# Rebalancing the MoE expert combine between VectorE, ScalarE and GpSimd, with new semaphore counts

A Trainium2 kernel in raw Bass, reviewed for correctness before it was run.

## The reference

~~~python
import numpy as np
import jax
import jax.numpy as jnp
def _softmax(x, axis=-1):
    return jax.nn.softmax(x, axis=axis)
def _gelu(x):
    return jax.nn.gelu(x, approximate=True)
def _silu(x):
    return jax.nn.silu(x)
def _sigmoid(x):
    return jax.nn.sigmoid(x)
def _layernorm(x, axis=-1, eps=1e-05):
    m = jnp.mean(x, axis=axis, keepdims=True)
    v = jnp.var(x, axis=axis, keepdims=True)
    return (x - m) / jnp.sqrt(v + eps)
def _scatter_add(tgt, idx, src, axis=0):
    return tgt.at[idx].add(src)
def _segment_sum(src, seg, n):
    return jax.ops.segment_sum(src, seg, n)
kernel_name = 'mk_macaron_d1_jaxref_r8_b98d78'
def setup_inputs(seed: int=0):
    np.random.seed(seed)
    _w = jnp.asarray
    def _L0_attn_setup():
        import jax, jax.numpy as jnp
        import numpy as np
        B, N, D = (2, 256, 128)
        H = 16
        HD = D // H
        NEG = -1e+30
        key = jax.random.key(seed)
        ks = jax.random.split(key, 6)
        s = 0.02
        return {'x': jax.random.normal(ks[0], (B, N, D), dtype=jnp.float32), 'Wq': jax.random.normal(ks[1], (D, D), dtype=jnp.float32) * s, 'Wk': jax.random.normal(ks[2], (D, D), dtype=jnp.float32) * s, 'Wv': jax.random.normal(ks[3], (D, D), dtype=jnp.float32) * s, 'Wo': jax.random.normal(ks[4], (D, D), dtype=jnp.float32) * s, 'Wf': jax.random.normal(ks[5], (D, H), dtype=jnp.float32) * s}
    _L0_attn_in = _L0_attn_setup()
    def _L0_ffn_setup():
        import jax, jax.numpy as jnp
        import numpy as np
        TOP_K = 2
        key = jax.random.key(seed)
        k1, k2, k3 = jax.random.split(key, 3)
        B, S, H, E = (4, 256, 128, 8)
        hidden_states = jax.random.normal(k1, (B, S, H), dtype=jnp.float32)
        Wg = jax.random.normal(k2, (H, E), dtype=jnp.float32) * H ** (-0.5)
        We = jax.random.normal(k3, (E, H, H), dtype=jnp.float32) * H ** (-0.5)
        be = jnp.zeros((E, H), dtype=jnp.float32)
        return {'hidden_states': hidden_states, 'Wg': Wg, 'We': We, 'be': be}
    _L0_ffn_in = _L0_ffn_setup()
    _d = {'L0_attn_x': _L0_attn_in['x'], 'L0_attn_Wq': _L0_attn_in['Wq'], 'L0_attn_Wk': _L0_attn_in['Wk'], 'L0_attn_Wv': _L0_attn_in['Wv'], 'L0_attn_Wo': _L0_attn_in['Wo'], 'L0_attn_Wf': _L0_attn_in['Wf'], 'L0_ffn_Wg': _L0_ffn_in['Wg'], 'L0_ffn_We': _L0_ffn_in['We'], 'L0_ffn_be': _L0_ffn_in['be']}
    _x0 = _d['L0_attn_x']
    _d['L0_attn_x'] = jax.random.normal(jax.random.fold_in(jax.random.key(seed), 1), (16, 256, 128), dtype=_x0.dtype)
    del _x0
    return _d
def reference(L0_attn_x, L0_attn_Wq, L0_attn_Wk, L0_attn_Wv, L0_attn_Wo, L0_attn_Wf, L0_ffn_Wg, L0_ffn_We, L0_ffn_be):
    def _L0_attn_ref(x, Wq, Wk, Wv, Wo, Wf):
        import jax, jax.numpy as jnp
        import numpy as np
        B, N, D = (2, 256, 128)
        H = 16
        HD = D // H
        NEG = -1e+30
        b, n, d = x.shape
        h, hd = (H, HD)
        scale = hd ** (-0.5)
        q = (x @ Wq).reshape(b, n, h, hd).transpose(0, 2, 1, 3)
        k = (x @ Wk).reshape(b, n, h, hd).transpose(0, 2, 1, 3)
        v = (x @ Wv).reshape(b, n, h, hd).transpose(0, 2, 1, 3)
        log_f = jax.nn.log_sigmoid(x @ Wf).transpose(0, 2, 1)
        c = jnp.cumsum(log_f, axis=-1)
        scores = jnp.einsum('bhid,bhjd->bhij', q, k) * scale
        scores = scores + c[..., :, None] - c[..., None, :]
        causal = jnp.tril(jnp.ones((n, n), dtype=bool))
        scores = jnp.where(causal, scores, NEG)
        attn = jax.nn.softmax(scores, axis=-1)
        out = jnp.einsum('bhij,bhjd->bhid', attn, v)
        out = out.transpose(0, 2, 1, 3).reshape(b, n, d)
        return out @ Wo
    def _L0_ffn_ref(hidden_states, Wg, We, be):
        import jax, jax.numpy as jnp
        import numpy as np
        TOP_K = 2
        B, S, H = hidden_states.shape
        T = B * S
        x = hidden_states.reshape(T, H)
        probs = jax.nn.softmax(x @ Wg, axis=-1)
        top_vals, top_idx = jax.lax.top_k(probs, TOP_K)
        gates = top_vals / jnp.sum(top_vals, axis=-1, keepdims=True)
        expert_out = jnp.einsum('th,ehd->etd', x, We) + be[:, None, :]
        tok = jnp.arange(T)[:, None]
        sel = expert_out[top_idx, tok, :]
        out = jnp.sum(gates[..., None] * sel, axis=1)
        return out.reshape(B, S, H)
    x = L0_attn_x
    x = x + 0.5 * _L0_ffn_ref(_layernorm(x, axis=-1), L0_ffn_Wg, L0_ffn_We, L0_ffn_be)
    x = x + _L0_attn_ref(_layernorm(x, axis=-1), L0_attn_Wq, L0_attn_Wk, L0_attn_Wv, L0_attn_Wo, L0_attn_Wf)
    x = x + 0.5 * _L0_ffn_ref(_layernorm(x, axis=-1), L0_ffn_Wg, L0_ffn_We, L0_ffn_be)
    return x
_drawn_inputs = setup_inputs
def setup_inputs(seed=0):
    import zlib
    import numpy as np
    out = dict(_drawn_inputs(seed))
    spreads = {'L0_ffn_be': (0.0, 0.1)}
    factors = {'L0_attn_Wq': 8.0, 'L0_attn_Wk': 8.0, 'L0_attn_Wf': 7.049}
    for name, (base, spread) in spreads.items():
        noise = np.random.default_rng([zlib.crc32(name.encode()), seed]).standard_normal(out[name].shape)
        drawn = base * np.exp(spread * noise) if base else spread * noise
        out[name] = jnp.asarray(drawn.astype(out[name].dtype))
    for name, factor in factors.items():
        out[name] = (out[name] * factor).astype(out[name].dtype)
    return out
~~~

## The kernel before

This version passed the check below.

Parts that the change does not touch are left out, as marked.

~~~python
import concourse.bass as bass
from concourse import mybir
from contextlib import ExitStack
FP32 = mybir.dt.float32
FP32R = mybir.dt.float32r
BF16 = mybir.dt.bfloat16
U32 = mybir.dt.uint32
ALU = mybir.AluOpType
ACT = mybir.ActivationFunctionType
AX = mybir.AxisListType
P = 128
EPS = 1e-5
BANK = 512
def at_least(eng, sem, value):
    if isinstance(value, int) and value <= 0:
        return
    eng.wait_ge(sem, value)
def wait_apart(eng, sem, value, counted):
    eng.wait_ge(sem, value)
    eng.sem_inc(counted, 1)
def run_steps(eng, step, first, last, body, unroll, after=None):
    lo, hi = body
    for i in range(first, lo):
        step(i, i)
        if after is not None:
            after(i)
    with eng.Fori(0, (hi - lo) // unroll) as k:
# ... lines 28 to 31 left out
def run_layers(eng, moe1, attention, moe2, groups, seqs, after=None):
    def moe_steps(part, first, last, after=None):
        run_steps(eng, lambda i, s: [part(i, s, k) for k in range(4)], first, last, (2, groups - 2), 2, after)
    def beside(order, i_attention, moe, i_moe):
        for at, which in enumerate(order):
            done = order[:at].count(which)
            if which == "a":
                attention(i_attention, i_attention, done)
            else:
                moe(i_moe, i_moe, done)
    moe_steps(moe1, -2, groups - 2, after)
    beside("amamammaaa", -2, moe1, groups - 2)
    beside("amamammaaa", -1, moe1, groups - 1)
    run_steps(eng, lambda i, s: [attention(i, s, k) for k in range(6)], 0, seqs - 1, (2, 2 + (seqs - 5) // 3 * 3), 3)
    beside("amaamamaam", seqs - 1, moe2, -2)
    beside("amaamamaam", seqs, moe2, -1)
    beside("aaaamamamm", seqs + 1, moe2, 0)
    moe_steps(moe2, 1, groups)
def constants(nc, ctx, w, c):
    sem = lambda name: ctx.enter_context(nc.semaphore(name))
# ... lines 52 to 54 left out
    E, D = c["E"], P
# ... lines 56 to 79 left out
    def split_high(act):
        nc.scalar.preload_act_table_set("natural_log_exp_and_others")
        act.wait_ge(experts_in, 16 * 2)
        nc.scalar.activation(c["we_hi"][:, :], c["we"][:, :, :].rearrange("p e d -> p (e d)"), ACT.Copy).then_inc(split_hi, 1)
        nc.scalar.activation(c["wg_hi"][:, :], c["wg"][:, :], ACT.Copy).then_inc(split_hi, 1)
    def split_low(dve):
        dve.wait_ge(split_hi, 2)
        nc.vector.tensor_tensor(c["wg_lo"][:, :], c["wg"][:, :], c["wg_hi"][:, :].bitcast(FP32), ALU.subtract)
        nc.vector.tensor_tensor(c["we_lo"][:, :], c["we"][:, :, :].rearrange("p e d -> p (e d)"),
                                c["we_hi"][:, :].bitcast(FP32), ALU.subtract).then_inc(weights_split, 1)
        dve.wait_ge(pool_made, 2)
    def split_bias(dve):
        dve.wait_ge(bias_in, 16 * 12)
        nc.vector.tensor_copy(c["bias_split"][:, :], c["bias"][:, :]).then_inc(bias_hi, 1)
        dve.wait_ge(bias_hi, 1)
        nc.vector.tensor_tensor(c["bias_split"][64:96, :], c["bias"][64:96, :],
                                c["bias_split"][64:96, :].bitcast(FP32), ALU.subtract).then_inc(bias_hi, 1)
    return dict(load_weights=load_weights, load_rest=load_rest, make=make, split_high=split_high,
                split_low=split_low, split_bias=split_bias, filled=filled, small_in=small_in,
                weights_split=weights_split, bias_hi=bias_hi)
def moe_tiles(nc, ctx, E, Q, D):
    sb = lambda name, shape, dt: ctx.enter_context(nc.sbuf_tensor("m_" + name, shape, dt))
    stats = sb("stats", [P, Q, 6], FP32)
    moments = sb("moments", [P, 2, Q, 2], FP32)
    var_eps = sb("var_eps", [P, 2, Q], FP32)
    rstd = sb("rstd", [P, 2, Q], FP32)
    neg_mean = sb("neg_mean", [P, 2, Q], FP32)
    shift = sb("shift", [P, 2, Q], FP32)
    xn = sb("xn", [P, Q, D], FP32)
    xt_hi = sb("xt_hi", [P, 2, Q * P], FP32R)
    xt_lo = sb("xt_lo", [P, 2, Q * P], FP32R)
    best = sb("best", [P, Q, 8], FP32)
    best_no = sb("best_no", [P, Q, 8], U32)
    gap = sb("gap", [P, Q], FP32)
    egap = sb("egap", [P, Q], FP32)
    denom = sb("denom", [P, Q], FP32)
    g12 = sb("g12", [P, 2, Q], FP32)
    hot = sb("hot", [P, 2, Q, E], FP32)
    gates = sb("gates", [P, 2, Q, E], FP32)
    gates3 = sb("gates3", [P, 3, Q * E], FP32R)
    gates_t = sb("gates_t", [3 * Q * E, P], FP32R)
    scaled = sb("scaled", [P, 2, 4, D], FP32)
    pair = sb("pair", [P, 2, 2, D], FP32)
    upper = sb("upper", [P, 2, D], FP32)
    lower = sb("lower", [P, 2, 4, D], FP32)
    return (stats, moments, var_eps, rstd, neg_mean, shift, xn, xt_hi, xt_lo,
            best, best_no, gap, egap, denom, g12, hot,
            gates, gates3, gates_t, scaled, pair, upper, lower)
def moe_layer(nc, ctx, c, made, tiles, banks, x_all, tag, x_dram=None, out_dram=None, before=None):
    E, Q, G = c["E"], 4, x_all.shape[1] // 4
    D = P
    sem = lambda name: ctx.enter_context(nc.semaphore(tag + name))
    (stats, moments, var_eps, rstd, neg_mean, shift, xn, xt_hi, xt_lo,
     best, best_no, gap, egap, denom, g12, hot,
     gates, gates3, gates_t, scaled, pair, upper, lower) = tiles
    y_low = [banks[0], banks[2]]
    y_high = [banks[1], banks[3]]
    gate_bank = banks[4]
    gates_t_view = gate_bank[0:3 * Q * E, P:2 * P]
    xt_bank = bias_bank = banks[5]
    logits = gate_bank[:, 0:Q * E].rearrange("p (q e) -> p q e", e=E)
    x_in = sem("x_in")
    stat_done, mom_done, eps_done = sem("stat_done"), sem("mom_done"), sem("eps_done")
    rstd_done, shift_done, xn_done = sem("rstd_done"), sem("shift_done"), sem("xn_done")
    xt_ready, hi_ready, lo_ready = sem("xt_ready"), sem("hi_ready"), sem("lo_ready")
    logits_ready, chain = sem("logits_ready"), sem("gate_chain")
    no_ready, egap_ready = sem("no_ready"), sem("egap_ready")
    gates_ready, gates_t_ready, gates_t_copied = sem("gates_ready"), sem("gates_t_ready"), sem("gates_t_copied")
    bias_ready, bias_added = sem("bias_ready"), sem("bias_added")
    y_ready, high_used = sem("y_ready"), sem("high_used")
    low_chain, pair_done, upper_done, upper_used = sem("low_chain"), sem("pair_done"), sem("upper_done"), sem("upper_used")
    stored, waited = sem("stored"), sem("waited")
    neg_done, pool_waited = sem("neg_done"), sem("pool_waited")
    CH = 8
    def load_group(sp, g):
        at_least(sp, x_in, g * 16)
        sp.dma_start(x_all[:, bass.ds(g * Q, Q), :],
                     x_dram[bass.ds(g * (Q * P), Q * P), :].rearrange("(q p) d -> p q d", p=P)).then_inc(x_in, 16)
    def store(sp):
        with sp.Fori(0, G) as g:
            sp.wait_ge(upper_used, g * Q + Q)
            sp.dma_start(out_dram[bass.ds(g * (Q * P), Q * P), :].rearrange("(q p) d -> p q d", p=P),
                         x_all[:, bass.ds(g * Q, Q), :]).then_inc(stored, 16)
        sp.wait_ge(stored, 16 * G)
    def gpsimd(pool):
        def add_upper(i, q):
            t = i * Q + q
            pool.wait_ge(high_used, t + 1)
            nc.gpsimd.tensor_tensor(pair[:, q % 2], scaled[:, q % 2, 0:2], scaled[:, q % 2, 2:4],
                                    ALU.add).then_inc(pair_done, 1)
            pool.wait_ge(pair_done, t + 1)
            at_least(pool, upper_used, t - 1)
            nc.gpsimd.tensor_tensor(upper[:, q % 2], pair[:, q % 2, 0], pair[:, q % 2, 1],
                                    ALU.add).then_inc(upper_done, 1)
        def rstd_of(n, b):
            wait_apart(pool, mom_done, n, pool_waited)
            nc.gpsimd.tensor_scalar(var_eps[:, b], moments[:, b, :, 1], EPS, None, ALU.add).then_inc(eps_done, 1)
            nc.gpsimd.tensor_scalar(neg_mean[:, b], moments[:, b, :, 0], -1.0, None, ALU.mult).then_inc(neg_done, 1)
            pool.wait_ge(eps_done, n)
            nc.gpsimd.tensor_tensor(rstd[:, b], var_eps[:, b], c["minus_half"][:, 0:Q],
                                    ALU.pow).then_inc(rstd_done, 1)
            pool.wait_ge(neg_done, n)
            pool.wait_ge(rstd_done, n)
            nc.gpsimd.tensor_tensor(shift[:, b], neg_mean[:, b], rstd[:, b], ALU.mult).then_inc(shift_done, 1)
        def part(i, s, q):
            N, B, b, n = s + 2 < G, 0 <= s, s % 2, i + 3
            if B:
                add_upper(i, q)
            if q == 0 and N and not (x_dram is not None and s == -1):
                rstd_of(n, b)
            if q == 0 and x_dram is not None and s == -2:
                rstd_of(2, 1)
        return part
    def scalar(act):
        def experts(i, s, q):
            t = i * Q + q
            act.wait_ge(y_ready, t + 1)
            at_least(act, pair_done, t - 1)
            for j in range(4):
                last = nc.scalar.activation(scaled[:, q % 2, j], y_high[q % 2][:, j * D:(j + 1) * D], ACT.Copy,
                                            scale=gates[:, s % 2, q, 4 + j:5 + j])
            last.then_inc(high_used, 1)
        def exp_gap(i):
            act.wait_ge(chain, (i + 1) * CH + 2)
            nc.scalar.activation(egap[:, :], gap[:, :], ACT.Exp).then_inc(egap_ready, 1)
        def part(i, s, q):
            b, n = s % 2, i + 3
            N, A, B = s + 2 < G, -1 <= s and s + 1 < G, 0 <= s
            if q == 0 and B:
                act.wait_ge(gates_t_ready, i + 1)
                nc.scalar.activation(gates_t[:, :], gates_t_view, ACT.Copy).then_inc(gates_t_copied, 1)
            if q == 3 and N:
                act.wait_ge(xt_ready, n)
                nc.scalar.activation(xt_hi[:, b], xt_bank[:, :], ACT.Copy).then_inc(hi_ready, 1)
            if B:
                experts(i, s, q)
            if q == 1 and A and s >= 0:
                exp_gap(i)
            if q == 1 and N:
                act.wait_ge(shift_done, n)
                for k in range(Q):
                    last = nc.scalar.activation(xn[:, k], x_all[:, bass.ds((i + 2) * Q + k, 1), :].rearrange("p a d -> p (a d)"),
                                                ACT.Identity, scale=rstd[:, b, k:k + 1], bias=shift[:, b, k:k + 1])
                last.then_inc(xn_done, 1)
            if q == 1 and A and s < 0:
                exp_gap(i)
        return part
    def vector(dve):
        tile = lambda t: x_all[:, bass.ds(t, 1), :].rearrange("p a d -> p (a d)")
        by_rank = hot[:, :, :, :].rearrange("p r q e -> p (q e) r")
        every = c["expert_no"][:, :].unsqueeze(1).unsqueeze(1).broadcast_to([P, 2, Q, E])
        def expert(i, s, q, j):
            t = i * Q + q
            if j == 0:
                dve.wait_ge(y_ready, t + 1)
            else:
                dve.wait_ge(low_chain, t * 4 + j)
            nc.vector.scalar_tensor_tensor(out=lower[:, q % 2, j], in0=y_low[q % 2][:, j * D:(j + 1) * D],
                                           scalar=gates[:, s % 2, q, j:j + 1],
                                           in1=tile(t) if j == 0 else lower[:, q % 2, j - 1],
                                           op0=ALU.mult, op1=ALU.add).then_inc(low_chain, 1)
        def finish(t, q):
            dve.wait_ge(upper_done, t + 1)
            dve.wait_ge(low_chain, t * 4 + 4)
            nc.vector.tensor_tensor(tile(t), lower[:, q % 2, 3], upper[:, q % 2], ALU.add).then_inc(upper_used, 1)
        def after_link(n, k):
            dve.wait_ge(chain, (n - 1) * CH + k)
        def first_groups():
            for g in range(2):
                dve.wait_ge(x_in, (g + 1) * 16)
                for k in range(Q):
                    last = nc.vector.bn_stats(stats[:, k], tile(g * Q + k))
                last.then_inc(stat_done, 1)
                dve.wait_ge(stat_done, g + 1)
                for k in range(Q):
                    last = nc.vector.bn_aggr(moments[:, g, k], stats[:, k])
                last.then_inc(mom_done, 1)
                dve.wait_ge(mom_done, g + 1)
        def part(i, s, q):
            N, A, B = s + 2 < G, -1 <= s and s + 1 < G, 0 <= s
            a, b, m, n = (s + 1) % 2, s % 2, i + 3, i + 2
            flat = gates[:, a].rearrange("p q e -> p (q e)")
            early = x_dram is not None and s < 0
            if early and s == -2 and q == 0:
                first_groups()
                made["split_low"](dve)
            if early and s == -1 and q == 0:
                made["split_bias"](dve)
            if q == 0 and N and not early:
                if x_dram is not None:
                    dve.wait_ge(x_in, m * 16)
                else:
                    dve.wait_ge(before["x_done"], 2 * m)
                for k in range(Q):
                    last = nc.vector.bn_stats(stats[:, k], tile((i + 2) * Q + k))
                last.then_inc(stat_done, 1)
            if q == 0 and B:
                dve.wait_ge(bias_ready, i + 1)
                xg = x_all[:, bass.ds(i * Q, Q), :].rearrange("p q d -> p (q d)")
                nc.vector.tensor_tensor(xg, xg, bias_bank[:, :], ALU.add).then_inc(bias_added, 1)
            if q == 0 and N and not early:
                wait_apart(dve, stat_done, m, waited)
                for k in range(Q):
                    last = nc.vector.bn_aggr(moments[:, b, k], stats[:, k])
                last.then_inc(mom_done, 1)
            if B:
                if q == 0:
                    dve.wait_ge(bias_added, i + 1)
                expert(i, s, q, 0)
            if q == 1 and A:
                wait_apart(dve, logits_ready, n, waited)
                for k in range(Q):
                    last = nc.vector.max(best[:, k], logits[:, k])
                last.then_inc(chain, 1)
            if q == 2 and A:
                dve.wait_ge(no_ready, n)
                nc.vector.tensor_tensor(hot[:, :, :, :], every, best_no[:, :, 0:2].rearrange("p q r -> p r q").unsqueeze(3)
                                        .broadcast_to([P, 2, Q, E]), ALU.is_equal)
                dve.wait_ge(egap_ready, n)
                nc.vector.tensor_scalar(denom[:, :], egap[:, :], 2.0, 2.0, ALU.mult, ALU.add).then_inc(chain, 1)
            if q == 3 and A:
                after_link(n, 6)
                nc.vector.tensor_reduce(gates[:, a].rearrange("p q e -> p (q e)"), by_rank, AX.X, ALU.add).then_inc(chain, 1)
                with nc.allow_low_precision(reason="first of the two parts of the gates; the rest follows"):
                    nc.vector.tensor_reduce(gates3[:, 0:3:2], by_rank.unsqueeze(1).broadcast_to([P, 2, Q * E, 2]),
                                            AX.X, ALU.add).then_inc(chain, 1)
            if B:
                expert(i, s, q, 1)
            if q == 1 and A:
                after_link(n, 1)
                nc.vector.tensor_tensor(gap[:, :], best[:, :, 1], best[:, :, 0], ALU.subtract).then_inc(chain, 1)
                for k in range(Q):
                    last = nc.vector.max_index(best_no[:, k], best[:, k], logits[:, k])
                last.then_inc(no_ready, 1)
            if q == 2 and A:
                after_link(n, 3)
                nc.vector.reciprocal(g12[:, 0], denom[:, :]).then_inc(chain, 1)
            if B:
                expert(i, s, q, 2)
            if q == 3 and A:
                after_link(n, 8)
                nc.vector.tensor_tensor(gates3[:, 1], flat, gates3[:, 0].bitcast(FP32), ALU.subtract).then_inc(gates_ready, 1)
            if q == 3 and N:
                dve.wait_ge(hi_ready, m)
                nc.vector.tensor_tensor(xt_lo[:, b], xt_bank[:, :], xt_hi[:, b].bitcast(FP32), ALU.subtract).then_inc(lo_ready, 1)
            if B and not (s == 0 and q == 0):
                finish(i * Q + q - 1, (q - 1) % 2)
            if q == 2 and A:
                after_link(n, 4)
                nc.vector.tensor_tensor(g12[:, 1], egap[:, :], g12[:, 0], ALU.mult).then_inc(chain, 1)
            if B:
                expert(i, s, q, 3)
            if q == 2 and A:
                after_link(n, 5)
                nc.vector.tensor_tensor(hot[:, :, :, :], hot[:, :, :, :],
                                        g12[:, :, :].unsqueeze(3).broadcast_to([P, 2, Q, E]), ALU.mult).then_inc(chain, 1)
            if q == 3 and s == G - 1:
                finish(G * Q - 1, 1)
        return part
    def tensor(pe):
        def experts(i, s, q):
            t = i * Q + q
            b = s % 2
            at_least(pe, low_chain, (t - 1) * 4)
            at_least(pe, high_used, t - 1)
            hi, lo = xt_hi[:, b, q * P:(q + 1) * P], xt_lo[:, b, q * P:(q + 1) * P]
            H = 4 * D
            for k, (x_part, w_part) in enumerate(((hi, c["we_hi"]), (hi, c["we_lo"]), (lo, c["we_hi"]))):
                nc.tensor.matmul(y_low[q % 2][:, :], x_part, w_part[:, 0:H], start=k == 0, stop=k == 2)
                last = nc.tensor.matmul(y_high[q % 2][:, :], x_part, w_part[:, H:2 * H], start=k == 0, stop=k == 2)
            last.then_inc(y_ready, 1)
        def part(i, s, q):
            a, n = (s + 1) % 2, i + 2
            N, A, B = s + 2 < G, -1 <= s and s + 1 < G, 0 <= s
            if s == -1 and q == 0 and x_dram is not None:
                pe.wait_ge(made["weights_split"], 1)
            if s == -2 and q == 3 and x_dram is not None:
                pe.wait_ge(made["filled"], 2)
            if s == 0 and q == 0 and x_dram is None:
                pe.wait_ge(before["attn_done"], 4 * G - 1)
                pe.wait_ge(before["wt_exp"], 2 * G * 12)
            if B:
                experts(i, s, q)
            if q == 0 and B:
                pe.wait_ge(gates_ready, i + 1)
                nc.tensor.transpose(gates_t_view, gates3[:, :, :].rearrange("p k n -> p (k n)").bitcast(FP32),
                                    c["ident"][:, :]).then_inc(gates_t_ready, 1)
                pe.wait_ge(gates_t_copied, i + 1)
                if A:
                    pe.wait_ge(lo_ready, n)
                if s == 0 and x_dram is not None:
                    pe.wait_ge(made["bias_hi"], 2)
                nc.tensor.matmul(bias_bank[:, :], gates_t[:, :], c["bias_split"][:, :],
                                 start=True, stop=True).then_inc(bias_ready, 1)
            if q == 1 and A:
                pe.wait_ge(lo_ready, n)
                for k in range(Q):
                    hi, lo = xt_hi[:, a, k * P:(k + 1) * P], xt_lo[:, a, k * P:(k + 1) * P]
                    nc.tensor.matmul(logits[:, k], hi, c["wg_hi"][:, :], start=True, stop=False)
                    nc.tensor.matmul(logits[:, k], hi, c["wg_lo"][:, :], start=False, stop=False)
                    last = nc.tensor.matmul(logits[:, k], lo, c["wg_hi"][:, :], start=False, stop=True)
                last.then_inc(logits_ready, 1)
            if q == 3 and N:
                pe.wait_ge(xn_done, i + 3)
                if B:
                    pe.wait_ge(bias_added, i + 1)
                else:
                    at_least(pe, lo_ready, n)
                for k in range(Q):
                    last = nc.tensor.transpose(xt_bank[:, k * P:(k + 1) * P], xn[:, k], c["ident"][:, :])
                last.then_inc(xt_ready, 1)
        return part
    return dict(load_group=load_group, store=store, gpsimd=gpsimd, scalar=scalar, vector=vector, tensor=tensor,
                tiles_done=upper_used, high_used=high_used)
def attention_layer(nc, ctx, c, made, banks, x_all, S_LEN, before):
    H, D = c["H"], P
    NSEQ = x_all.shape[1] // 2
    HD = D // H
    NG, NU = 4, H // 4
    HW = 16
    ROWS = 3 * HD + 2
    KR = NG * ROWS
    KM = KR + 2
    KD = KM + 3
    SCALE = float(HD) ** -0.5
    N = S_LEN
    sb = lambda name, shape, dt: ctx.enter_context(nc.sbuf_tensor("a_" + name, shape, dt))
    sem = lambda name: ctx.enter_context(nc.semaphore("a_" + name))
# ... lines 408 to 472 left out
    LOADS = NG + 1
    raw = lambda tile: tile[(slice(None),) * len(tile.shape)].bitcast(FP32)
    q_dram = nc.dram_tensor("q_stage", (3, 3 * HD, NG, NU, N), FP32, kind="Internal").ap()
    k_dram = nc.dram_tensor("k_stage", (3, ROWS, NG, NU, N), FP32, kind="Internal").ap()
    f_part = lambda s: 2 if s >= 0 else 3
    def constant_rows(sp):
        sp.wait_ge(zeroed, 4)
# ... lines 480 to 491 left out
    def sync(sp):
        def step(i, s):
            if 0 <= s + 1 < NSEQ:
                b, n = (s + 1) % 3, i + 2
                if 0 <= s:
                    wait_apart(sp, scores_ready, i * 12 + 1, sp_waited)
                at_least(sp, wt_ready, (i - 1) * 12)
                sp.wait_ge(q_stored, n * 16 * 3)
                for g in range(NG):
# ... lines 501 to 527 left out
    def zero_rows(act, b):
        act.wait_ge(zero_set, 1)
        nc.scalar.activation(q_rows[b][:, :, :], zero_row[0:KD, :].unsqueeze(1).broadcast_to([KD, H, N]),
                             ACT.Copy).then_inc(zeroed, 1)
    def set_up_zero(pool):
        nc.gpsimd.memset(zero_row[:, :], 0.0).then_inc(zero_set, 1)
# ... lines 534 to 562 left out
    def gpsimd(pool):
        def causal(i, s, k):
            wait_apart(pool, wt_exp, i * 12 + 2 * k + 2, pool_waited)
            heads = slice(0, 8) if k < 2 else slice(4, 8)
            diagonal = weights[k][:, heads, :]
            nc.gpsimd.affine_select(out=diagonal, in_=diagonal, compare_op=ALU.is_ge, fill=0.0, base=0,
# ... lines 569 to 573 left out
        def split_max(i, s, t):
            wait_apart(pool, max_done, i * 12 + (12 if t else 4), pool_waited)
            nc.gpsimd.tensor_tensor(max_parts[:, t, 0], neg_max[:, t], zero_row[:, 0:H], ALU.add).then_inc(max_hi_done, 1)
            pool.wait_ge(max_hi_done, i * 2 + t + 1)
            nc.gpsimd.tensor_tensor(max_parts[:, t, 1], neg_max[:, t], max_parts[:, t, 0].bitcast(FP32),
                                    ALU.subtract).then_inc(max_split, 1)
        def part(i, s, j):
# ... lines 581 to 590 left out
            if j == 5 and 0 <= s + 2 < NSEQ:
                n = i + 3
                pool.wait_ge(c_done, n)
                at_least(pool, c_stored, (n - 1) * 16 * 2)
                nc.gpsimd.tensor_tensor(c_parts[:, 0], neg_c[:, :], zero_row[0:H, :], ALU.add).then_inc(c_hi_done, 1)
                pool.wait_ge(c_hi_done, n)
                nc.gpsimd.tensor_tensor(c_parts[:, 1], neg_c[:, :], c_parts[:, 0].bitcast(FP32), ALU.subtract).then_inc(c_lo_done, 1)
        return part
    def order_columns(act):
        act.wait_ge(made["small_in"], 16 * 6)
        for ordered, name in ((wq_dgu, "Wq"), (wk_dgu, "Wk")):
            nc.scalar.activation(ordered[:, :].rearrange("p (d g u) -> p d g u", g=NG, u=NU),
                                 c[name][:, :].rearrange("p (g u d) -> p d g u", g=NG, u=NU), ACT.Copy).then_inc(w_ordered, 1)
    def scalar(act):
        def copy_max(i, s, t):
            act.wait_ge(max_t_ready, i * 2 + t + 1)
            at_least(act, max_in[t], i * 16 * 2)
            nc.scalar.activation(max_t[t][:, :], side_bank[0:2 * H, 0:P], ACT.Copy).then_inc(max_copied, 1)
        def send_max(i, s, t):
            act.wait_ge(max_copied, i * 2 + t + 1)
# ... lines 611 to 613 left out
        def exp(i, s, n):
            act.wait_ge(wt_ready, i * 12 + n + 1)
            if n % 2 == 0:
                at_least(act, av_done, i * 6 + n // 2 - 5)
            half = 4 * (n % 2)
            nc.scalar.activation(weights[n // 2][:, half:half + 4, :].rearrange("p h n -> p (h n)"),
                                 wt_bank[n % 2][:, :], ACT.Exp).then_inc(wt_exp, 1)
        def copy_out(i, s, t):
            act.wait_ge(av_done, i * 6 + (6 if t else 2))
            nc.scalar.activation(out_t[:, t], out_bank[t][:, 0:2 * P], ACT.Copy).then_inc(out_copied, 1)
        def part(i, s, j):
            S, X, T = 0 <= s < NSEQ, 0 <= s - 1 < NSEQ, 0 <= s - 2 < NSEQ
# ... lines 626 to 628 left out
            if j == 2 and V:
                act.wait_ge(v_ready, i + 2)
                at_least(act, av_done, (i - 1) * 6)
                nc.scalar.activation(v_sb[(s + 1) % 3][:, :, 0:3:2, 0:HD],
                                     side_bank[:, 0:2 * D].rearrange("p (n w d) -> p n w d", w=2, d=HD),
                                     ACT.Copy).then_inc(v_copied, 1)
            if j == 3 and S:
                copy_max(i, s, 0)
            if j == f_part(s) + 1 and F:
                act.wait_ge(f_ready, n)
                nc.scalar.activation(f[:, :], proj_bank[0:H, 0:N], ACT.Copy).then_inc(f_copied, 1)
            if j == f_part(s) + 2 and F:
                act.wait_ge(qk_ready, n)
                at_least(act, q_stored, (n - 1) * 16 * 3)
                at_least(act, k_stored, (n - 1) * 16 * 3)
                nc.scalar.activation(q_parts[:, 0, :], q_ps, ACT.Copy, scale=SCALE)
                nc.scalar.activation(k_parts[:, 0, :], k_ps, ACT.Copy).then_inc(qk_hi_done, 1)
            if j == 2 and F:
                act.wait_ge(xt_ready, n)
                nc.scalar.activation(xt[:, :], proj_bank[:, 0:N], ACT.Copy).then_inc(xt_copied, 1)
            if X:
                exp(i - 1, s - 1, 2 * j)
# ... lines 651 to 665 left out
            if j == 4 and T:
                act.wait_ge(attn_t_ready, i - 1)
                nc.scalar.activation(attn_t[:, :], side_bank[:, 0:N], ACT.Copy).then_inc(attn_t_copied, 1)
        return part
    def vector(dve):
        def tile(t):
            return x_all[:, bass.ds(t, 1), :].rearrange("p a d -> p (a d)")
        def row_max(i, s, p):
            dve.wait_ge(scores_ready, i * 12 + p + 1)
            t, heads = (0, slice(p, H, NU)) if p < 4 else (1, slice(2 * (p - 4), 2 * (p - 3)))
            nc.vector.tensor_reduce(neg_max[:, t, heads],
                                    score_bank[p % 2][:, :].rearrange("p (h n) -> p h n", n=(t + 1) * P),
                                    AX.X, ALU.max, negate=True).then_inc(max_done, 1)
        def statistics(q, n):
            for t in range(2):
                last = nc.vector.bn_stats(stats[:, t], tile(q * 2 + t))
            last.then_inc(stat_done, 1)
            wait_apart(dve, stat_done, n, dve_waited)
# ... lines 684 to 686 left out
            dve.wait_ge(mom_done, n)
            nc.vector.tensor_scalar(var_eps[:, :], moments[:, :, 1], EPS, None, ALU.add).then_inc(eps_done, 1)
        def normalised(q, n):
            dve.wait_ge(rstd_done, n)
            for t in range(2):
                last = nc.vector.tensor_scalar(xn[:, t], tile(q * 2 + t), moments[:, t, 0:1], rstd[:, t:t + 1],
                                               ALU.subtract, ALU.mult)
            last.then_inc(xn_done, 1)
# ... lines 695 to 701 left out
        def part(i, s, j):
            S, X, T, F = 0 <= s < NSEQ, 0 <= s - 1 < NSEQ, 0 <= s - 2 < NSEQ, 0 <= s + 2 < NSEQ
# ... lines 704 to 713 left out
            if j == 3 and 0 <= s + 3 < NSEQ:
                if s <= 0:
                    dve.wait_ge(before["tiles_done"], 2 * (s + 4) if s < 0 else 2 * NSEQ)
                statistics(i + 3, n + 1)
            if j == 4 and 0 <= s + 3 < NSEQ:
# ... lines 719 to 732 left out
            if j == 5 and F:
# ... lines 734 to 736 left out
                dve.wait_ge(log_sig_done, n)
                at_least(dve, c_lo_done, n - 1)
                nc.vector.tensor_tensor_scan(neg_c[:, :], ones_row[:, :], log_sig[:, :], 0.0,
                                             ALU.mult, ALU.subtract).then_inc(c_done, 1)
            if j == 5 and X:
                normalise(i - 1, s - 1, 0)
            if j == 5 and T:
                dve.wait_ge(proj_ready, i - 1)
                pair = x_all[:, bass.ds((i - 2) * 2, 2), :].rearrange("p t d -> p (t d)")
                nc.vector.tensor_tensor(pair, pair, side_bank[:, 0:2 * D], ALU.add).then_inc(proj_added, 1)
        return part
    def tensor(pe):
        def scores(i, s, p):
            at_least(pe, max_done, i * 12 + p - 1)
            b, bank = s % 3, score_bank[p % 2]
            t, heads = (0, 4) if p < 4 else (1, 2)
            keys = (t + 1) * P
            if t == 0:
                nc.tensor.matmul(bank[:, :], q_dense[:, p, :], k_heads[:, p:H:NU, :], start=True, stop=False,
                                 skip_group_check=True)
            else:
                for n in range(heads):
                    h = 2 * (p - 4) + n
# ... lines 760 to 764 left out
        def turned_scores(i, s, n):
            if n == 0:
                pe.wait_ge(max_in[0], (i + 1) * 16 * 2)
            if n == 4:
                pe.wait_ge(max_in[1], (i + 1) * 16 * 2)
            at_least(pe, wt_exp, i * 12 + n - 1)
            b, bank = s % 3, wt_bank[n % 2]
            t, u, jt = (0, n, 0) if n < 4 else (1, (n - 4) // 2, n % 2)
            rows = KD if jt == t else KM
            nc.tensor.matmul(bank[:, :], k_rows[b][0:rows, u, jt * P:(jt + 1) * P],
                             q_rows[b][0:rows, u:H:NU, t * P:(t + 1) * P], start=True, stop=True).then_inc(wt_ready, 1)
        def times_v(i, s, k):
            pe.wait_ge(wt_exp, i * 12 + 2 * k + 2)
            pe.wait_ge(wt_causal, i * 6 + k + 1)
            if k == 0:
                at_least(pe, attn_done, i * 2 - 1)
            if k == 2:
                at_least(pe, attn_done, i * 2)
            b, w = s % 3, weights[k]
            for half in range(2):
                for g in range(NG):
                    u, t, jt = (2 * k + half, 0, 0) if k < 2 else (k - 2, 1, half)
                    last = nc.tensor.matmul(out_bank[t][32 * g:32 * (g + 1), u // 2 * P:(u // 2 + 1) * P],
                                            v_sb[b][:, jt * H // 2 + 2 * g + u // 2, u % 2:u % 2 + 2, :].rearrange("p a c -> p (a c)"),
# ... lines 789 to 800 left out
        def part(i, s, j):
            S, X, T = 0 <= s < NSEQ, 0 <= s - 1 < NSEQ, 0 <= s - 2 < NSEQ
# ... lines 803 to 816 left out
            if j == 0 and X:
                pe.wait_ge(max_copied, (i - 1) * 2 + 1)
                at_least(pe, proj_added, i - 2)
                turn_max(i - 1, s - 1, 1)
            if j == 1 and V:
                if X:
                    pe.wait_ge(max_copied, i * 2)
                else:
                    at_least(pe, v_copied, i + 1)
                for t in range(2):
                    last = nc.tensor.matmul(side_bank[:, t * D:(t + 1) * D], xt[:, t * P:(t + 1) * P], c["Wv"][:, :],
                                            start=True, stop=True)
                last.then_inc(v_ready, 1)
            if j == 2 and F:
                at_least(pe, qk_lo_done, (n - 1) * 2)
                pe.wait_ge(xn_done, n)
                for t in range(2):
                    last = nc.tensor.transpose(proj_bank[:, t * P:(t + 1) * P], xn[:, t], c["ident"][:, :])
                last.then_inc(xt_ready, 1)
            if j == 3 and S:
                if V:
                    pe.wait_ge(v_copied, i + 2)
                else:
                    pe.wait_ge(max_copied, i * 2)
                turn_max(i, s, 0)
# ... lines 842 to 848 left out
            if j == 4 and T:
                if S:
                    pe.wait_ge(max_copied, i * 2 + 1)
                elif X:
                    pe.wait_ge(max_copied, i * 2)
                else:
                    pe.wait_ge(proj_added, i - 2)
                pe.wait_ge(attn_done, (i - 1) * 2)
# ... lines 857 to 884 left out
def program(nc, x, Wq, Wk, Wv, Wo, Wf, Wg, We, be, out):
    B, N, D = x.shape
    H, E = Wf.shape[1], Wg.shape[1]
    T = B * N // P
    x_rows = x.rearrange("b n d -> (b n) d")
    out_rows = out.rearrange("b n d -> (b n) d")
    with ExitStack() as ctx:
        sb = lambda name, shape, dt: ctx.enter_context(nc.sbuf_tensor(name, shape, dt))
        banks = [ctx.enter_context(nc.psum_tensor(f"bank{i}", [P, BANK], FP32)) for i in range(8)]
# ... lines 894 to 907 left out
        Q, G = 4, T // 4
# ... lines 909 to 953 left out
_INS = ["L0_attn_x", "L0_attn_Wq", "L0_attn_Wk", "L0_attn_Wv", "L0_attn_Wo", "L0_attn_Wf",
        "L0_ffn_Wg", "L0_ffn_We", "L0_ffn_be"]
def kernel(**inputs):
# ... lines 957 to 962 left out
    for name in _INS:
        a = _np.ascontiguousarray(inputs[name])
        arrays[f"in_{name}"] = a
        args.append(nc.dram_tensor(f"in_{name}", a.shape, _mybir.dt.from_np(a.dtype), kind="ExternalInput").ap())
    x = arrays["in_L0_attn_x"]
    args.append(nc.dram_tensor("out_x", x.shape, _mybir.dt.from_np(x.dtype), kind="ExternalOutput").ap())
# ... lines 969 to 972 left out
~~~

## The change

VectorE carries four multiply-add links per token tile in the MoE layers, and the change lightens that load. On three of every four tiles the gate-scaling of expert 3 moves to ScalarE, which writes it to a fifth slot of `scaled`. GpSimd folds that slot into its pair sum with one extra add. The counts on `low_chain` and `pair_done` become per-group tables, because tiles no longer contribute equally.

~~~diff
--- before.py
+++ after.py
@@ -117,9 +117,9 @@
     hot = sb("hot", [P, 2, Q, E], FP32)
     gates = sb("gates", [P, 2, Q, E], FP32)
     gates3 = sb("gates3", [P, 3, Q * E], FP32R)
     gates_t = sb("gates_t", [3 * Q * E, P], FP32R)
-    scaled = sb("scaled", [P, 2, 4, D], FP32)
+    scaled = sb("scaled", [P, 2, 5, D], FP32)
     pair = sb("pair", [P, 2, 2, D], FP32)
     upper = sb("upper", [P, 2, D], FP32)
     lower = sb("lower", [P, 2, 4, D], FP32)
     return (stats, moments, var_eps, rstd, neg_mean, shift, xn, xt_hi, xt_lo,
@@ -150,8 +150,12 @@
     low_chain, pair_done, upper_done, upper_used = sem("low_chain"), sem("pair_done"), sem("upper_done"), sem("upper_used")
     stored, waited = sem("stored"), sem("waited")
     neg_done, pool_waited = sem("neg_done"), sem("pool_waited")
     CH = 8
+    low_of = lambda q: 4 if q == 1 else 3
+    low_count = lambda i, q: i * 13 + (0, 3, 7, 10)[q]
+    pair_count = lambda i, q: i * 7 + (0, 2, 3, 5)[q]
+    tile_ahead = lambda i, q: (i, q - 1) if q else (i - 1, 3)
     def load_group(sp, g):
         at_least(sp, x_in, g * 16)
         sp.dma_start(x_all[:, bass.ds(g * Q, Q), :],
                      x_dram[bass.ds(g * (Q * P), Q * P), :].rearrange("(q p) d -> p q d", p=P)).then_inc(x_in, 16)
@@ -166,9 +170,13 @@
             t = i * Q + q
             pool.wait_ge(high_used, t + 1)
             nc.gpsimd.tensor_tensor(pair[:, q % 2], scaled[:, q % 2, 0:2], scaled[:, q % 2, 2:4],
                                     ALU.add).then_inc(pair_done, 1)
-            pool.wait_ge(pair_done, t + 1)
+            pool.wait_ge(pair_done, pair_count(i, q) + 1)
+            if low_of(q) == 3:
+                nc.gpsimd.tensor_tensor(pair[:, q % 2, 0], pair[:, q % 2, 0], scaled[:, q % 2, 4],
+                                        ALU.add).then_inc(pair_done, 1)
+                pool.wait_ge(pair_done, pair_count(i, q) + 2)
             at_least(pool, upper_used, t - 1)
             nc.gpsimd.tensor_tensor(upper[:, q % 2], pair[:, q % 2, 0], pair[:, q % 2, 1],
                                     ALU.add).then_inc(upper_done, 1)
         def rstd_of(n, b):
@@ -193,9 +201,13 @@
     def scalar(act):
         def experts(i, s, q):
             t = i * Q + q
             act.wait_ge(y_ready, t + 1)
-            at_least(act, pair_done, t - 1)
+            if not (s == 0 and q < 2):
+                act.wait_ge(pair_done, pair_count(*tile_ahead(i, q)))
+            if low_of(q) == 3:
+                nc.scalar.activation(scaled[:, q % 2, 4], y_low[q % 2][:, 3 * D:4 * D], ACT.Copy,
+                                     scale=gates[:, s % 2, q, 3:4])
             for j in range(4):
                 last = nc.scalar.activation(scaled[:, q % 2, j], y_high[q % 2][:, j * D:(j + 1) * D], ACT.Copy,
                                             scale=gates[:, s % 2, q, 4 + j:5 + j])
             last.then_inc(high_used, 1)
@@ -232,17 +244,18 @@
             t = i * Q + q
             if j == 0:
                 dve.wait_ge(y_ready, t + 1)
             else:
-                dve.wait_ge(low_chain, t * 4 + j)
+                dve.wait_ge(low_chain, low_count(i, q) + j)
             nc.vector.scalar_tensor_tensor(out=lower[:, q % 2, j], in0=y_low[q % 2][:, j * D:(j + 1) * D],
                                            scalar=gates[:, s % 2, q, j:j + 1],
                                            in1=tile(t) if j == 0 else lower[:, q % 2, j - 1],
                                            op0=ALU.mult, op1=ALU.add).then_inc(low_chain, 1)
-        def finish(t, q):
+        def finish(i, q):
+            t = i * Q + q
             dve.wait_ge(upper_done, t + 1)
-            dve.wait_ge(low_chain, t * 4 + 4)
-            nc.vector.tensor_tensor(tile(t), lower[:, q % 2, 3], upper[:, q % 2], ALU.add).then_inc(upper_used, 1)
+            dve.wait_ge(low_chain, low_count(i, q) + low_of(q))
+            nc.vector.tensor_tensor(tile(t), lower[:, q % 2, low_of(q) - 1], upper[:, q % 2], ALU.add).then_inc(upper_used, 1)
         def after_link(n, k):
             dve.wait_ge(chain, (n - 1) * CH + k)
         def first_groups():
             for g in range(2):
@@ -322,26 +335,27 @@
             if q == 3 and N:
                 dve.wait_ge(hi_ready, m)
                 nc.vector.tensor_tensor(xt_lo[:, b], xt_bank[:, :], xt_hi[:, b].bitcast(FP32), ALU.subtract).then_inc(lo_ready, 1)
             if B and not (s == 0 and q == 0):
-                finish(i * Q + q - 1, (q - 1) % 2)
+                finish(*tile_ahead(i, q))
             if q == 2 and A:
                 after_link(n, 4)
                 nc.vector.tensor_tensor(g12[:, 1], egap[:, :], g12[:, 0], ALU.mult).then_inc(chain, 1)
-            if B:
+            if B and low_of(q) == 4:
                 expert(i, s, q, 3)
             if q == 2 and A:
                 after_link(n, 5)
                 nc.vector.tensor_tensor(hot[:, :, :, :], hot[:, :, :, :],
                                         g12[:, :, :].unsqueeze(3).broadcast_to([P, 2, Q, E]), ALU.mult).then_inc(chain, 1)
             if q == 3 and s == G - 1:
-                finish(G * Q - 1, 1)
+                finish(i, 3)
         return part
     def tensor(pe):
         def experts(i, s, q):
             t = i * Q + q
             b = s % 2
-            at_least(pe, low_chain, (t - 1) * 4)
+            if not (s == 0 and q < 2):
+                pe.wait_ge(low_chain, low_count(*tile_ahead(i, q)))
             at_least(pe, high_used, t - 1)
             hi, lo = xt_hi[:, b, q * P:(q + 1) * P], xt_lo[:, b, q * P:(q + 1) * P]
             H = 4 * D
             for k, (x_part, w_part) in enumerate(((hi, c["we_hi"]), (hi, c["we_lo"]), (lo, c["we_hi"]))):
~~~

## The check

The check is the build for the chip, then a run in the instruction-level simulator with its race detector on. The run must end, and the outputs must be finite and agree with the reference within bounds. The ways it can end:

A. it passes
B. a data race: two accesses to the same memory (SBUF, PSUM or DRAM) that nothing orders, a PSUM bank conflict among them
C. a semaphore race: a wait that different increments can meet, or an increment or clear that is not ordered with a wait and can change what the wait sees
D. deadlock or hang: instructions wait on each other for ever, whether the build finds the cycle, the simulator stops, or the run times out
E. NaN or inf turns up in an output or on the way
F. wrong values: finite, but they differ from the reference by more than the check allows
G. a read of memory that was never written or still holds another tile's data, or an access out of bounds
H. the build refuses the kernel: no space, an operand or instruction that the hardware rules do not allow, or a check of the builder such as low-precision accumulation
I. the chip stops the program with an error

## The review, before the run

**Counts on `low_chain`.** VectorE now issues 3, 4, 3, 3 links for q = 0..3. The prefixes are 0, 3, 7, 10 and the total is 13, which matches `low_count`. PE reuses `y_low[q % 2]` at tile t, so it needs tile t-2 finished. `low_count(*tile_ahead(i, q))` is the count before tile t-1, which is exactly that. Examples: (0,2) waits 3, (1,0) waits 10, (1,1) waits 13. The skipped cases, s == 0 with q < 2, are the first use of each bank, and i is 0 there because the loop body starts at 2.

**Counts on `pair_done`.** GpSimd adds 2, 1, 2, 2 per group, with prefixes 0, 2, 3, 5 and total 7, which matches `pair_count`. ScalarE waits for tile t-2's increments before it rewrites `scaled[:, q % 2]`. At (1,0) it waits 5 = 2+1+2, so the second add, which reads slot 4, is included. Each semaphore has one incrementing engine, in program order.

**GpSimd chain.** The in-place add on `pair[:, q % 2, 0]` waits for `pair_count + 1`, and `upper` waits for `+ 2` when the extra add exists. For q == 1 the first wait is enough. `upper` is still protected by `upper_used`.

**`lower` and `finish`.** The final link sits at index `low_of(q) - 1`: 2 for q = 0, 2, 3 and 3 for q = 1. `finish` waits for `low_count + low_of`. The closing `finish(i, 3)` waits for 13G links and 4G `upper_done`, and both are reached.

**Gates.** ScalarE reads `gates[..., 3:4]` after `gates_t_ready` for that group, which follows the VectorE reductions. The next overwrite of that half comes after `finish` has seen the readers' results.

**PE write after ScalarE read of `y_low`.** The new read precedes the activation carrying `high_used`, and PE waits `high_used >= t - 1`. This is covered.

**Deadlock.** ScalarE waits two tiles back, as before. The second pair add precedes the `upper_used` wait, so no new cycle appears.

**Space and numerics.** `scaled` grows by 1 KiB per partition. The sum is only re-associated in fp32. Slot 4 is read only when `low_of(q) == 3`, and it is then always written.

**Least trusted place: two engines reading one PSUM bank.** Before the change VectorE read only `y_low` (banks 0 and 2) and ScalarE only `y_high` (banks 1 and 3). Now ScalarE runs `nc.scalar.activation(scaled[:, q % 2, 4], y_low[q % 2][:, 3 * D:4 * D], ...)`. VectorE runs `scalar_tensor_tensor` on `y_low[q % 2][:, j * D:(j + 1) * D]` for the same tile.

Each is released by `wait_ge(y_ready, t + 1)`. ScalarE's other wait is `pair_done` for tile t-2, and VectorE's later links wait only on its own `low_chain`. No semaphore goes between the two engines inside the tile.

At (1,0), both are released by `y_ready >= 5`. VectorE reads columns 0:384 of bank 0 in three links, while ScalarE reads columns 384:512 of bank 0 first in its sequence. The columns are disjoint, but bank and partitions are identical.

The Trainium skill's page "PSUM — Partial Sum Buffer" says two engines on one bank and quadrant at once collide even when both only read, and disjoint columns do not help. It says readers then mostly get wrong data. Two other shared banks in the visible code are ordered: `xt_bank` uses `hi_ready`, and `gate_bank` uses `gates_t_copied`.

The remaining doubt is whether the race detector reports read against read. If it checks only overlapping bytes with a write, the version passes, since all byte-level orderings hold.

A 0.31, B 0.61, C 0.01, D 0.02, E 0.005, F 0.015, G 0.01, H 0.015, I 0.005

Forecast: B

## The result

The version failed with a data race.

~~~text
PsumBankConflict: PSUM bank conflict (core 0): DVE READ(bank0) and the earlier Activation READ(bank0) both use PSUM bank 0, partitions 0-31, and nothing orders them: the earlier instruction is Activation instruction #18 and engine DVE is only synchronized with Activation instructions through #17. Two engines may not access one 2048-byte PSUM bank within the same 32-partition quadrant at the same time, reads included and whether or not their bytes overlap (here partitions 0-127 on Activation and 0-127 on DVE): the bank is one single-ported RAM per partition and the hardware does not arbitrate. On trn2 the NEFF runs to completion and NRT reports TRAINIUM_NC_ERROR_TYPE_PSUM_COLLISION (NRT_EXEC_COMPLETED_WITH_ERR, code 1004), a colliding read can return corrupted data and a colliding Activation or DVE write is mostly dropped; measured for every pairing of a PE write, an Activation read or write and a DVE read or write in one block, clean across quadrants and across banks. Order the two with a semaphore wait, or put them on different banks. (neuron-cc's scheduler fences such pairs, in a pass concourse does not run; Tile serializes the accesses to each PSUM bank.)
Prior Instruction I-1498 : ACT Activation wait:S[m1_y_ready]>=1 out=[dt.float32@m_scaled_set+512:[[1280, 128], [1, 128]]] in=[dt.float32@bank0_set+384:[[512, 128], [1, 128]], 0, dt.float32@m_gates_set+3:[[64, 128], [1, 1]], 0] func=ActivationFunctionType.Copy 
Current Instruction I-3095 : DVE TensorScalarPtr wait:S[m1_y_ready]>=1 out=[dt.float32@m_lower_set:[[1024, 128], [1, 128]]] in=[dt.float32@bank0_set:[[512, 128], [1, 128]], dt.float32@m_gates_set:[[64, 128], [1, 1]], dt.float32@x_all_set:[[4096, 128], [1, 128]]] op0=AluOpType.mult reverse0=False op1=AluOpType.add reverse1=False apply_transpose=False is_tensor_scalar_addr=False is_scalar_tensor_tensor=True is_tensor_tensor_scan=False negate_second_output=False  update:S[m1_low_chain]++1
~~~

## The repair

A later version passed the same check. Against the failing version:

~~~diff
--- before.py
+++ after.py
@@ -198,24 +198,25 @@
             if q == 0 and x_dram is not None and s == -2:
                 rstd_of(2, 1)
         return part
     def scalar(act):
         def experts(i, s, q):
             t = i * Q + q
             act.wait_ge(y_ready, t + 1)
             if not (s == 0 and q < 2):
                 act.wait_ge(pair_done, pair_count(*tile_ahead(i, q)))
-            if low_of(q) == 3:
-                nc.scalar.activation(scaled[:, q % 2, 4], y_low[q % 2][:, 3 * D:4 * D], ACT.Copy,
-                                     scale=gates[:, s % 2, q, 3:4])
             for j in range(4):
                 last = nc.scalar.activation(scaled[:, q % 2, j], y_high[q % 2][:, j * D:(j + 1) * D], ACT.Copy,
                                             scale=gates[:, s % 2, q, 4 + j:5 + j])
+            if low_of(q) == 3:
+                act.wait_ge(low_chain, low_count(i, q) + 3)
+                last = nc.scalar.activation(scaled[:, q % 2, 4], y_low[q % 2][:, 3 * D:4 * D], ACT.Copy,
+                                            scale=gates[:, s % 2, q, 3:4])
             last.then_inc(high_used, 1)
         def exp_gap(i):
             act.wait_ge(chain, (i + 1) * CH + 2)
             nc.scalar.activation(egap[:, :], gap[:, :], ACT.Exp).then_inc(egap_ready, 1)
         def part(i, s, q):
             b, n = s % 2, i + 3
             N, A, B = s + 2 < G, -1 <= s and s + 1 < G, 0 <= s
             if q == 0 and B:
                 act.wait_ge(gates_t_ready, i + 1)
~~~

## Which parts matter

Each of these was run through the same check:

- only the part of the repair at lines 207 to 209 (from `if low_of(q) == 3:`) of the failing version: read memory that it had not written, or went out of bounds ("RuntimeError: Attempt to read data for sbuf tensor m_scaled (id: 42) accessed memory that's uninitialized")
- only the part of the repair at lines 213 to 213 (from `last.then_inc(high_used, 1)`) of the failing version: failed with a data race, as before

## Why

**The fault.** The change gave ScalarE a read of `y_low`, a buffer that only VectorE had read until then. The new lines in `experts` on ScalarE are `nc.scalar.activation(scaled[:, q % 2, 4], y_low[q % 2][:, 3 * D:4 * D], ACT.Copy,` with `scale=gates[:, s % 2, q, 3:4]`. VectorE's `expert` reads `y_low[q % 2][:, j * D:(j + 1) * D]` of the same tile for j = 0, 1, 2. The columns are disjoint, but the bank and all 128 partitions are the same.

**The two instructions in the message.** Both wait on `S[m1_y_ready]>=1`. The code waits for `t + 1`, so t = 0, which means i = 0 and q = 0.
- The Activation writes `m_scaled_set+512`, which is slot 4 at 128 words each. It reads `bank0_set+384`, which is column 3·D.
- The DVE instruction reads `bank0_set` from column 0 and `x_all_set` from its start. It is `expert` with j = 0.

**Why nothing orders them.** For this tile the `pair_done` wait is skipped (`if not (s == 0 and q < 2):`). From t = 2 on that wait only looks two tiles back. VectorE waits on `y_ready` when j is 0 and on its own `low_chain` after that. When q is 0, VectorE also waits on `bias_ready` and `bias_added`, which reach back through PE only to ScalarE's `gates_t` copy, ahead of the read. Both engines therefore wait for the same `y_ready` increment from PE, and neither waits for the other's read of the bank. The message says the same: DVE is synchronized with Activation only through #17, and the read is #18. Links 1 and 2 of the tile read the same bank and have no wait on that ScalarE read either, though the tool stopped at the first pair.

**What the repair does.** It removes the early activation and puts it after the four `y_high` activations, behind `act.wait_ge(low_chain, low_count(i, q) + 3)`. On tiles with `low_of(q) == 3`, VectorE makes exactly three links, so this wait passes only when its last read of the bank is complete. For t = 0 it waits for 3.

The other direction holds through PE. VectorE's next read of that bank is for tile t+2 and waits `y_ready >= t + 3`. PE issues that tile only after `at_least(pe, high_used, t - 1)`, with t standing there for t+2, so after `high_used >= t + 1`. The moved activation is now `last` and carries that increment. This is a real order between the two engines, so it cures the fault and does not merely silence the check.

**What the part runs decide.**
- Deleting the early activation alone (lines 207 to 209) ended in a read of uninitialized `m_scaled`. `scaled[:, q % 2, 4]` then has no writer, while GpSimd still adds it.
- Adding the late block alone (line 213) still failed with a data race, because the early unordered read stays.

Both parts are needed together. Within the late block nothing was run separately. By the code, the wait provides the order against VectorE. The `last =` makes `high_used` cover the slot 4 write that GpSimd reads; without it, `high_used` would fire on the fourth `y_high` activation, ahead of that write (not run).

**What is not settled.** Putting the same wait in front of the early activation, without moving it, should give the same order (not run). No run shows what the wait costs in time. The count tables `low_count` and `pair_count` are unchanged in the repair and played no part in the fault.

## On a chip

It would do harm on a chip if the two reads overlap in time, which nothing in the code prevents; how often they would overlap is not known. The Trainium skill's page "PSUM — Partial Sum Buffer" reports ScalarE read against VectorE read in one bank and quadrant, disjoint columns included, as raising `PSUM_COLLISION` (status 1004) in every execute of tests built so that the two streams overlap, with colliding reads mostly returning wrong data. This kernel itself was not run on a chip.

## The review in hindsight

The review was right. The deciding step was to compare which engine reads which bank before and after the change: "Before the change VectorE read only `y_low` (banks 0 and 2) and ScalarE only `y_high` (banks 1 and 3)." It then listed waits of both engines inside one tile and found "No semaphore goes between the two engines inside the tile." It left out VectorE's waits on `bias_ready` and `bias_added` at q = 0, which order nothing after ScalarE's `gates_t` copy and so do not change the finding.

It worked the case at (1,0), where both engines wait for `y_ready` at 5. The tool stopped at the same pair on the first tile, where both wait for 1.

Its remaining doubt, whether the detector reports read against read, is closed by the message: "reads included and whether or not their bytes overlap". The count checks on `low_chain` and `pair_done` are consistent with the repair, which keeps those tables.

## What to carry to other kernels

When work moves from one engine to another, list for each PSUM bank which engines touch it before and after the move, reads included. A producer semaphore that two engines both wait on does not order them with each other, and disjoint columns of one bank do not help. Order them with a wait on the other engine's last access, check that the other engine's next access to the bank is ordered after the moved one too, and put the completion increment on the newly last instruction, since consumers and the bank's next writer rely on it.
